# A change to a kernel

A Trainium2 kernel in raw Bass. Each change is traced through the code before it is run; then its result is given, and at the end why.

## The inputs

From the reference program:

~~~python
kernel_name = 'mk_adaln_d2_jaxref_r8_429ca6'
~~~

The reference program's inputs, by name, type and shape:

~~~text
L0_attn_x: float32 [32, 256, 128]
L0_attn_w_q: float32 [128, 128]
L0_attn_w_k: float32 [128, 128]
L0_attn_w_v: float32 [128, 128]
L0_attn_g_q: float32 [8]
L0_attn_g_k: float32 [8]
L0_attn_w_o: float32 [128, 128]
L0_attn_b_o: float32 [128]
L0_attn_gamma: float32 [128]
L0_attn_beta: float32 [128]
L0_ffn_controller: float32 [128, 32, 4]
L0_ffn_f1: float32 [128, 32, 4, 32]
L0_ffn_bias: float32 [32, 4, 32]
L0_ffn_f2: float32 [32, 4, 32, 128]
L0_c: float32 [32, 128]
L0_wmod: float32 [128, 768]
L1_attn_Wq: float32 [128, 128]
L1_attn_bq: float32 [128]
L1_attn_Wk: float32 [128, 128]
L1_attn_bk: float32 [128]
L1_attn_Wv: float32 [128, 128]
L1_attn_bv: float32 [128]
L1_attn_Wo: float32 [128, 128]
L1_attn_bo: float32 [128]
L1_ffn_w1_w: float32 [512, 128]
L1_ffn_w1_s: float32 [512]
L1_ffn_w2_w: float32 [512, 128]
L1_ffn_w2_s: float32 [512]
L1_ffn_h1_w: float32 [512, 512]
L1_ffn_h1_s: float32 [512]
L1_ffn_h2_w: float32 [512, 512]
L1_ffn_h2_s: float32 [512]
L1_ffn_w3_w: float32 [128, 512]
L1_ffn_w3_s: float32 [128]
L1_c: float32 [32, 128]
L1_wmod: float32 [128, 768]
~~~

## The kernel

This version passes the check below. Parts that the changes do not touch are left out, as marked.

~~~python
from contextlib import ExitStack
import numpy as np
import concourse.bass as bass
from concourse import mybir
F32 = mybir.dt.float32
F32R = mybir.dt.float32r
F16 = mybir.dt.float16
BF16 = mybir.dt.bfloat16
I32 = mybir.dt.int32
ALU = mybir.AluOpType
ACT = mybir.ActivationFunctionType
AX = mybir.AxisListType
P = 128
B = 32
T = 256
D = 128
TT = T // P
H = 16
# ... lines 19 to 28 left out
NORM_FLOOR = 1e-24
SPLIT_SCALE = 64.0
COLLAPSE, SHARPNESS = 0.27, 15.0
RSQRT_MAGIC = float(0x5F3759DF)
RSQRT_STEPS = 9
RSQRT_LEAD = 0.375
# ... lines 35 to 40 left out
def wait(eng, sem, n):
    if isinstance(n, int) and n <= 0:
        return
    eng.wait_ge(sem, n)
def keep_busy(nc, dst, ident16, n):
    for _ in range(n):
# ... lines 47 to 56 left out
    def sem(name):
        return dram["semaphores"].enter_context(nc.semaphore("s1_" + name))
    def sb(name, shape, dt=F32):
        return ctx.enter_context(nc.sbuf_tensor("s1_" + name, shape, dt))
    modcol, ident, wqk, bqk, small = (sbuf[k] for k in ("modcol", "ident", "wqk1", "bqk1", "small_scores"))
    squared, most, moved, step = map(sem, ("squared", "most", "moved", "step"))
    mod2, mod2max = sb("mod2", [P, 2, B]), sb("mod2max", [P, 2])
    w2, ones, b2 = sb("w2", [P, 2 * D]), sb("ones", [P, 1]), sb("b2", [1, 2 * D])
    terms, whead, bhead, h2 = sb("terms", [1, 2]), sb("whead", [1, 2 * H]), sb("bhead", [1, 2 * H]), sb("h2", [1, 4])
# ... lines 66 to 100 left out
    def sem(name):
        return dram["semaphores"].enter_context(nc.semaphore(name))
# ... lines 103 to 118 left out
    modcol = sbuf["modcol"]
# ... lines 120 to 140 left out
        def _(act):
            act.wait_ge(cond_loaded, 32)
            nc.scalar.activation(cond_tanh[:, :, :], cond[:, :, :], ACT.Tanh, scale=0.5).then_inc(tanh_ready, 1)
# ... lines 144 to 158 left out
        def _(pool):
            for what, value in dram["fills"]:
                last = nc.gpsimd.memset(what, value)
# ... lines 162 to 205 left out
    def sem(name):
        s = ctx.enter_context(nc.semaphore("a0_" + name))
        numbers.append(s.num)
        return s
    def sb(name, shape, dt=F32):
        return ctx.enter_context(nc.sbuf_tensor("a0_" + name, shape, dt))
    X, ident, ident16 = sbuf["X"], sbuf["ident"], sbuf["ident16"]
    vpad, probs = sbuf["vpad"], sbuf["probs"]
    wqk, wv, wo, gammacol, betacol, gqk = (sbuf[k] for k in ("wqk0", "wv0", "wo0", "gamma", "beta", "gqk"))
    minus_half, eps, biases = sbuf["minus_half"], sbuf["eps"], sbuf["biases"]
# ... lines 216 to 224 left out
    xhat, scaled, h, xn = (sb(n, [P, TT, D]) for n in ("xhat", "scaled", "h", "xn"))
# ... lines 226 to 235 left out
    unread = sb("unread", [P, 1])
# ... lines 237 to 244 left out
    stats1_done, moments1_done, vareps1_done, rstd1_done, xhat_done = map(sem, ("stats1", "moments1", "vareps1", "rstd1", "xhat"))
    scaled_done, h_done = sem("scaled"), sem("h")
    stats2_done, moments2_done, vareps2_done, rstd2_done, xn_done = map(sem, ("stats2", "moments2", "vareps2", "rstd2", "xn"))
    turned, hT_done, xnT_done, qk_psum, vl_psum = map(sem, ("turned", "hT", "xnT", "qk_psum", "vl_psum"))
    squares_done, norm2_done, newton, qkn_done, logits_done = map(sem, ("squares", "norm2", "newton", "qkn", "logits"))
    gate_in_done, gate_tanh_done, gates_done, values_done = map(sem, ("gate_in", "gate_tanh", "gates", "values"))
    hi_done, lo_done, stacks_done, qT_done, kT_done = map(sem, ("hi", "lo", "stacks", "qT", "kT"))
# ... lines 252 to 259 left out
    def tile(b, t):
        return X[:, bass.ds(b * TT + t, 1), :] if not isinstance(b, int) else X[:, b * TT + t:b * TT + t + 1, :]
# ... lines 262 to 304 left out
            def turn(n):
                pe.wait_ge(h_done, n + 1)
                pe.wait_ge(xn_done, n + 1)
                wait(pe, qT_done, n - 1)
                for i, src in enumerate((h, xn)):
                    for t in range(TT):
                        last = nc.tensor.transpose(PT[:, (i * TT + t) * P:(i * TT + t + 1) * P], src[:, t, :], ident[:, :])
                last.then_inc(turned, 1)
# ... lines 313 to 691 left out
        def _(pool):
            pool.sem_clear(range(min(numbers), max(numbers) + 1))
# ... lines 694 to 696 left out
CB_ = 8
NCHUNK = B // CB_
# ... lines 699 to 702 left out
HB = 4
def experts_0(nc, ctx, dram, sbuf, psum):
    def sem(name):
        return dram["semaphores"].enter_context(nc.semaphore("e_" + name))
    def sb(name, shape, dt=F32):
        return ctx.enter_context(nc.sbuf_tensor("e_" + name, shape, dt))
    X, ident, minus_half, eps = (sbuf[k] for k in ("X", "ident", "minus_half", "eps"))
# ... lines 710 to 712 left out
    stats, moments = sb("stats", [P, TT, 6]), sb("moments", [P, TT, 2])
    vareps, rstd = sb("vareps", [P, TT]), sb("rstd", [P, TT])
# ... lines 715 to 721 left out
    relued = [sb(f"relued{i}", [P, EB, CG]) for i in range(ROUNDS)]
# ... lines 723 to 728 stand in the diff
    bank = [psum[:, 512 * i:512 * (i + 1)] for i in range(8)]
    B_HT, B_TAKEN = bank[0][:, 0:T], bank[0][:, T:2 * T]
    B_SCORE, B_OUT = bank[1][:, 0:T], bank[1][:, T:2 * T]
# ... lines 732 to 734 left out
    stats_done, moments_done, vareps_done, rstd_done, centred_done, h_done = map(
        sem, ("stats", "moments", "vareps", "rstd", "centred", "h"))
    turned, turned_done, logits_psum, best_done, takenT_done = map(
        sem, ("turned", "turned_done", "logits_psum", "best", "takenT"))
# ... lines 739 to 762 left out
    with nc.Block() as block:
        @block.sync
        def _(sp):
            def load(n):
                wait(sp, mod_loaded, 16 * n)
                wait(sp, h_done, n - HB + 1)
                sp.dma_start(mod_norm[n % HB][:, :, :], rows_of(n, ROW_CB0, 2)).then_inc(mod_loaded, 16)
            def load_gates(m):
# ... lines 771 to 776 stand in the diff
            for n in range(HB, B):
# ... lines 778 to 783 stand in the diff
        def _(pe):
            def turn(i):
# ... lines 786 to 886 left out
            for i in range(STEPS):
# ... lines 888 to 899 left out
                    second_matrices(i, m, 2 * (s - 2))
# ... lines 901 to 906 stand in the diff
# ... lines 907 to 930 left out
        def _(act):
# ... lines 932 to 948 left out
            def relu(m, r):
# ... lines 950 to 955 stand in the diff
# ... lines 956 to 963 left out
                if s in (2, 3):
                    results_out(act, nc.scalar.copy, given_act, m, 2 * (s - 2) + 1, 2)
                if front(i - 1):
# ... lines 967 to 972 stand in the diff
                wait(pool, moments_done, n + 1)
                nc.gpsimd.tensor_tensor(vareps[:, :], moments[:, :, 1], eps[:, 0:TT], ALU.add).then_inc(vareps_done, 1)
                wait(pool, vareps_done, n + 1)
                wait(pool, h_done, n)
                nc.gpsimd.tensor_tensor(rstd[:, :], vareps[:, :], minus_half[:, 0:TT], ALU.pow).then_inc(rstd_done, 1)
# ... lines 978 to 983 stand in the diff
# ... lines 984 to 987 left out
                if s in QUARTERS:
# ... lines 989 to 994 stand in the diff
                wait(dve, moments_done, n)
                for t in range(TT):
                    last = nc.vector.bn_stats(stats[:, t, :], X[:, n * TT + t, :])
                last.then_inc(stats_done, 1)
# ... lines 999 to 1049 left out
            for i in range(STEPS):
# ... lines 1051 to 1068 left out
                if s in (2, 3):
# ... lines 1070 to 1078 stand in the diff
            sbuf["a1"][key] = dram["semaphores"].enter_context(nc.semaphore("a1_" + name))
        return sbuf["a1"][key]
    def sb(name, shape, dt=F32):
        if name not in sbuf["a1"]:
            sbuf["a1"][name] = ctx.enter_context(nc.sbuf_tensor("a1_" + name, shape, dt))
        return sbuf["a1"][name]
    X, ident, minus_half, eps, modcol = (sbuf[k] for k in ("X", "ident", "minus_half", "eps", "modcol"))
    vpad, wqk, wv, wo, bqk, bv, rope = (sbuf[k] for k in ("vpad1", "wqk1", "wv1", "wo1", "bqk1", "bv1", "rope"))
    mod_gate = [sb(f"mod_gate{i}", [P, 2, D]) for i in range(2)]
    stats, moments, vareps, rstd = sb("stats", [P, TT, 6]), sb("moments", [P, TT, 2]), sb("vareps", [P, TT]), sb("rstd", [P, TT])
    xhat, hT = sb("xhat", [P, TT, D]), [sb(f"hT{i}", [P, T]) for i in range(2)]
# ... lines 1090 to 1097 left out
    delta, unread = sb("delta", [P, TT, D]), sb("unread", [P, 1])
# ... lines 1099 to 1104 left out
    stats_done, moments_done, vareps_done, rstd_done, xhat_done = map(sem, ("stats", "moments", "vareps", "rstd", "xhat"))
    turned, hT_done, qk_psum, qk_done, v_psum, values_done = map(sem, ("turned", "hT", "qk_psum", "qk", "v_psum", "values"))
    by_cos_done, rope_products, rope_done, hi_done, stacks_done = map(sem, ("by_cos", "rope_products", "rope", "hi", "stacks"))
# ... lines 1108 to 1116 left out
    def tile(b, t):
        return X[:, bass.ds(b * TT + t, 1), :] if not isinstance(b, int) else X[:, b * TT + t:b * TT + t + 1, :]
# ... lines 1119 to 1127 left out
    if with_max:
# ... lines 1129 to 1132 left out
        max_psum, rowmax_done, max_hi, max_lo, max_turned, maxT_done, sel_loaded, sel_done = map(
# ... lines 1134 to 1140 stand in the diff
            sp.dma_start(mod_gate[p][:, :, :], gate_rows(n)).then_inc(mod_gate_loaded[p], 16)
# ... lines 1142 to 1150 left out
    def tensor(pe):
        def turn(n):
            pe.wait_ge(xhat_done, n + 1)
            wait(pe, values_done, n - 1)
            for t in range(TT):
                last = nc.tensor.transpose(PT[:, t * P:(t + 1) * P], xhat[:, t, :], ident[:, :])
            last.then_inc(turned, 1)
# ... lines 1158 to 1285 left out
        heads(B - 1, 1, G - 1)
# ... lines 1287 to 1293 stand in the diff
            dst = (kT if k == 1 else qT)[p]
            nc.scalar.copy(dst[:, 2:4, :].rearrange("p g k -> p (g k)"), PQ).then_inc(odd_out, 1)
# ... lines 1296 to 1315 left out
        stacks_out(0, 0, 3)
# ... lines 1317 to 1325 stand in the diff
            pool.wait_ge(moments_done, n + 1)
            nc.gpsimd.tensor_tensor(vareps[:, :], moments[:, :, 1], eps[:, 0:TT], ALU.add).then_inc(vareps_done, 1)
            pool.wait_ge(vareps_done, n + 1)
            wait(pool, xhat_done, n)
            nc.gpsimd.tensor_tensor(rstd[:, :], vareps[:, :], minus_half[:, 0:TT], ALU.pow).then_inc(rstd_done, 1)
# ... lines 1331 to 1348 left out
        norm(1)
        rotate(0)
# ... lines 1351 to 1358 stand in the diff
            for t in range(TT):
                last = nc.vector.bn_stats(stats[:, t, :], tile(n, t)[:, 0, :])
            last.then_inc(stats_done, 1)
            wait(dve, xhat_done, n)
# ... lines 1363 to 1367 left out
        def norm_b(n):
            dve.wait_ge(rstd_done, n + 1)
            wait(dve, turned, n)
            for t in range(TT):
                last = nc.vector.tensor_scalar(xhat[:, t, :], tile(n, t)[:, 0, :], moments[:, t, 0:1], rstd[:, t:t + 1], ALU.subtract, ALU.mult)
            last.then_inc(xhat_done, 1)
# ... lines 1374 to 1504 left out
        split(1)
        stepped(dve, 0, B - 1, 1, 14, step)
# ... lines 1507 to 1514 stand in the diff
            sbuf["a1"][key] = dram["semaphores"].enter_context(nc.semaphore("a1_" + name))
        return sbuf["a1"][key]
    def sb(name, shape, dt=F32):
        if name not in sbuf["a1"]:
            sbuf["a1"][name] = ctx.enter_context(nc.sbuf_tensor("a1_" + name, shape, dt))
        return sbuf["a1"][name]
    X, ident, ident16, minus_half, eps, modcol = (sbuf[k] for k in ("X", "ident", "ident16", "minus_half", "eps", "modcol"))
# ... lines 1522 to 1524 left out
    stats, moments, vareps, rstd = sb("stats", [P, TT, 6]), sb("moments", [P, TT, 2]), sb("vareps", [P, TT]), sb("rstd", [P, TT])
    xhat, hT = sb("xhat", [P, TT, D]), [sb(f"hT{i}", [P, T]) for i in range(2)]
# ... lines 1527 to 1535 left out
    unread = sb("unread", [P, 1])
# ... lines 1537 to 1543 left out
    stats_done, moments_done, vareps_done, rstd_done, xhat_done = map(sem, ("stats", "moments", "vareps", "rstd", "xhat"))
    turned, hT_done, qk_psum, qk_done, v_psum, values_done = map(sem, ("turned", "hT", "qk_psum", "qk", "v_psum", "values"))
    by_cos_done, rope_products, rope_done, hi_done, stacks_done = map(sem, ("by_cos", "rope_products", "rope", "hi", "stacks"))
# ... lines 1547 to 1555 left out
    def tile(b, t):
        return X[:, bass.ds(b * TT + t, 1), :] if not isinstance(b, int) else X[:, b * TT + t:b * TT + t + 1, :]
# ... lines 1558 to 1564 left out
    def there(b):
        return not isinstance(b, int) or 0 <= b < B
    def table(i, lo, hi):
# ... lines 1568 to 1574 stand in the diff
            wait(sp, wo_done, n - 1)
# ... lines 1576 to 1583 left out
    def tensor(pe):
        def turn(n):
            pe.wait_ge(xhat_done, n + 1)
            wait(pe, values_done, n - 1)
            wait(pe, qT_done, n - 1)
            for t in range(TT):
                last = nc.tensor.transpose(PT[:, t * P:(t + 1) * P], xhat[:, t, :], ident[:, :])
            last.then_inc(turned, 1)
# ... lines 1592 to 1660 left out
        def step(b, p):
            for pair in range(CHUNKS // 2):
# ... lines 1663 to 1684 left out
                if pair == 3:
                    if there(b - 1):
# ... lines 1687 to 1694 stand in the diff
            nc.scalar.copy(oT[:, :], PP[:, 0:T]).then_inc(oT_done, 1)
# ... lines 1696 to 1700 left out
        def step(b, p):
            for c in range(CHUNKS):
                if there(b):
                    prob(b, c)
# ... lines 1705 to 1714 stand in the diff
            wait(pool, rstd_done, n)
            pool.wait_ge(moments_done, n + 1)
            nc.gpsimd.tensor_tensor(vareps[:, :], moments[:, :, 1], eps[:, 0:TT], ALU.add).then_inc(vareps_done, 1)
            pool.wait_ge(vareps_done, n + 1)
            wait(pool, xhat_done, n)
            nc.gpsimd.tensor_tensor(rstd[:, :], vareps[:, :], minus_half[:, 0:TT], ALU.pow).then_inc(rstd_done, 1)
# ... lines 1721 to 1726 left out
        def gate(n, p):
# ... lines 1728 to 1730 left out
            pool.wait_ge(xhat_done, n + 1)
            nc.gpsimd.tensor_tensor(tiles(n), tiles(n), mod_gate[p][:, 1:2, :].broadcast_to([P, TT, D]),
                                    ALU.add).then_inc(x_biased, 1)
# ... lines 1734 to 1746 stand in the diff
            wait(dve, moments_done, n)
# ... lines 1748 to 1756 left out
        def norm_b(n):
            dve.wait_ge(rstd_done, n + 1)
            wait(dve, turned, n)
            for t in range(TT):
                last = nc.vector.tensor_scalar(xhat[:, t, :], tile(n, t)[:, 0, :], moments[:, t, 0:1], rstd[:, t:t + 1], ALU.subtract, ALU.mult)
            last.then_inc(xhat_done, 1)
# ... lines 1763 to 1800 left out
        def low(n, p):
            dve.wait_ge(hi_done, n + 1)
            nc.vector.tensor_tensor(kstack[p][:, :, 2:4, :], twice(1), kstack[p][:, :, 0:2, :], ALU.subtract)
            nc.vector.tensor_tensor(qstack[p][:, :, 1:4:2, :], twice(0), qstack[p][:, :, 0:4:2, :], ALU.subtract).then_inc(stacks_done, 1)
# ... lines 1805 to 1829 left out
        def step(b, p):
            if there(b + 2):
                turned_out(b + 2, p)
            if there(b - 2):
# ... lines 1834 to 1839 stand in the diff
                add_biases(b + 2)
            if there(b + 1):
                values(b + 1, 1 - p)
            if there(b + 2):
# ... lines 1844 to 1849 stand in the diff
                divide(b - 1)
# ... lines 1851 to 1853 left out
            if there(b + 1):
# ... lines 1855 to 1860 stand in the diff
    vpad = sbuf["vpad1"]
    zeroed = dram["semaphores"].enter_context(nc.semaphore("s1_zeroed"))
    with nc.Block() as block:
        @block.gpsimd
        def _(pool):
# ... lines 1866 to 1874 left out
        def _(dve):
            nc.vector.tensor_copy(sbuf["ident_r"][:, :], sbuf["ident"][:, :])
FT = 512
FTT = FT // P
FB = FT // T
NT = B * T // FT
# ... lines 1881 to 1889 stand in the diff
            sbuf["ffn"][key] = dram["semaphores"].enter_context(nc.semaphore("f_" + name))
        return sbuf["ffn"][key]
    def sb(name, shape, dt=F32):
# ... lines 1893 to 1911 stand in the diff
    tanh_done, gated_done = sem("tanh"), sem("gated")
    psum_done = [sem(f"psum{i}") for i in range(4)]
# ... lines 1914 to 1921 stand in the diff
        return ap[:, bass.ds(n * FB + i, 1)] if not isinstance(n, int) else ap[:, n * FB + i:n * FB + i + 1]
# ... lines 1923 to 1951 left out
    def tensor(pe):
# ... lines 1953 to 1958 left out
        def product(dst, layer, w0, k, first, last):
            parts = (hi, lo) if split else (full,)
            for i, part in enumerate(parts):
                ins = nc.tensor.matmul(dst, weights[:, w0:w0 + P], part[layer][:, k, :],
# ... lines 1963 to 1974 stand in the diff
            wait(pe, full_done[1], n * KH + (m - 1))
            first, second = pair(m)
# ... lines 1977 to 2003 left out
        def step(n):
# ... lines 2005 to 2007 left out
            for m in range(KH):
# ... lines 2009 to 2012 left out
                if m == 1 and norms:
                    turn(n + 2)
            for m in range(KH):
# ... lines 2016 to 2025 stand in the diff
    def scalar(act):
        def high(n, k):
            act.wait_ge(full_done[1], n * KH + (k + 1))
# ... lines 2029 to 2058 left out
        for m in range(KH):
            gate(0, m)
            if split:
# ... lines 2062 to 2081 stand in the diff
                low(1, n + 1, 0)
                low(1, n + 1, 1)
            if norms:
                low(0, n + 2, 0)
            if gated_next:
                low(1, n + 1, 2)
# ... lines 2088 to 2131 stand in the diff
            nc.vector.scalar_tensor_tensor(out=gated[:, m % 2, :], in0=tanh[:, m % 2, :], scalar=1.0, in1=pair(m)[0],
                                           op0=ALU.add, op1=ALU.mult).then_inc(gated_done, 1)
            dve.wait_ge(gated_done, n * KH + (m + 1))
# ... lines 2135 to 2144 left out
        def residual(n):
            dve.wait_ge(turned_back, n + 1)
            nc.vector.tensor_tensor(tiles(n), tiles(n), bank[6].rearrange("p (t d) -> p t d", t=FTT), ALU.add).then_inc(x_done, 1)
# ... lines 2148 to 2163 stand in the diff
                gate(n + 1, 2)
                gate(n + 1, 3)
            low(3, n, 1)
# ... lines 2167 to 2228 stand in the diff
            return ctx.enter_context(nc.sbuf_tensor(name, shape, dt))
        psum_all = ctx.enter_context(nc.psum_tensor("psum_all", [P, 8 * 512], F32))
        psum = psum_all[:, :]
        X = sb("X", [P, B * TT, D])
        sbuf = {
# ... lines 2234 to 2248 stand in the diff
        dram["out"], dram["out_stored"] = out_view, ctx.enter_context(nc.semaphore("out_stored"))
        dram["loads"] = [(sbuf["ident"][:, :], ins["ident"])]
        dram["fills"] = [(sbuf["minus_half"][:, :], -0.5), (sbuf["eps"][:, :], LN_EPS)]
        dram["fills"] += [(sbuf["biases"][:, i:i + 1], v) for i, v in enumerate((-COLLAPSE * SHARPNESS, 0.625, 0.3125))]
        dram["experts_loaded"], dram["ffn_loaded"] = ctx.enter_context(nc.semaphore("experts_loaded")), ctx.enter_context(nc.semaphore("ffn_loaded"))
# ... lines 2254 to 2266 left out
        with ExitStack() as layer:
            def sbe(name, shape, dt=F32):
                return layer.enter_context(nc.sbuf_tensor(name, shape, dt))
# ... lines 2270 to 2294 left out
            with ExitStack() as first:
                experts_0(nc, first, dram, sbuf, psum)
        with ExitStack() as layer:
# ... lines 2298 to 2322 stand in the diff
                    @block.sync
                    def _(sp):
                        either(sp, small, "sync", bounded, general)
                    @block.tensor
                    def _(pe):
                        either(pe, small, "tensor", bounded, general)
                    @block.scalar
                    def _(act):
                        either(act, small, "scalar", bounded, general)
                    @block.gpsimd
                    def _(pool):
                        either(pool, small, "gpsimd", bounded, general)
# ... lines 2335 to 2345 stand in the diff
                    def _(sp):
                        either(sp, fits, "sync", exact, general)
                    @block.tensor
                    def _(pe):
                        either(pe, fits, "tensor", exact, general)
                    @block.scalar
                    def _(act):
                        either(act, fits, "scalar", exact, general)
                    @block.gpsimd
                    def _(pool):
                        either(pool, fits, "gpsimd", exact, general)
                    @block.vector
                    def _(dve):
                        either(dve, fits, "vector", exact, general)
# ... lines 2360 to 2408 left out
    ins = {k: nc.dram_tensor(f"in_{k}", v.shape, mybir.dt.from_np(v.dtype), kind="ExternalInput").ap() for k, v in arrays.items()}
# ... lines 2410 to 2412 left out
~~~

## The check

Each version is built for the chip and then run in the instruction-level simulator with its race detector on. The run must end, and the outputs must be finite and agree with the reference within bounds. A version can fail by a data race, a semaphore race, a deadlock, NaN or inf, wrong values, a read of memory that it has not written, or a refusal by the build. The simulator fills memory that was never written with NaN and refuses most reads of bytes that still belong to an earlier tile. The race detector takes semaphore waits and drains, with what follows from them, as order. Queue order serves between TensorE's matmuls and transposes, except in the row-tile case below; on another engine it does not order a compute instruction's write after an earlier compute instruction's read, whatever the distance. It also counts as data races, when nothing orders them, two engines on one PSUM bank and 32-partition quadrant, reads included; two matmuls from different row tiles of one tiling mode into one bank and quadrant; and two Pool instructions in which different Q7 cores both read or both write the same 16 partitions, the cores being counted from each operand's start partition. A wait on an engine's compute instruction covers its earlier compute instructions. Most reads of SBUF or PSUM bytes last written under another tensor's name are refused, padding included.

## Change 1, to the kernel above

~~~diff
--- before.py
+++ after.py
@@ -723,6 +723,13 @@
     givenT = [sb(f"givenT{i}", [P, TG, D]) for i in range(4)]
     delta = [sb(f"delta{i}", [P, TT, D]) for i in range(2)]
     unread = sb("unread", [P, 1])
+    pieces = dram["check_pieces"]
+    piece = [sb(f"piece{i}", [P, CHECK]) for i in range(2)]
+    piece_r, lost_sums = sb("piece_r", [P, CHECK], F32R), sb("lost_sums", [P, len(pieces)])
+    worst, total = sb("worst", [P, 1]), sb("total", [1, 1])
+    piece_loaded = [sem(f"piece_loaded{i}") for i in range(2)]
+    piece_rounded, piece_compared, piece_summed = map(sem, ("piece_rounded", "piece_compared", "piece_summed"))
+    worst_done, worst_turned, total_done = map(sem, ("worst", "worst_turned", "total"))
     tie_parts, part_rows = sb("tie_parts", [P, GT], BF16), sb("part_rows", [P, P], BF16)
     sent = [s[:, :].rearrange("p (s g) -> p s g", g=CG) for s in slots]
     given = [s[:, :].rearrange("p (g s) -> p g s", s=SLOTS) for s in slots]
@@ -771,6 +778,10 @@
                 wait(sp, delta_done, m * CB_)
                 for j in range(CB_):
                     sp.dma_start(gates[:, j, :], rows_of(m * CB_ + j, ROW_GB0, 1)).then_inc(gates_loaded, 16)
+            def load_piece(k):
+                if 0 <= k < len(pieces):
+                    wait(sp, piece_summed, k - 1)
+                    sp.dma_start(piece[k % 2][:, :], pieces[k]).then_inc(piece_loaded[k % 2], 16)
             for n in range(HB):
                 load(n)
             load_gates(0)
@@ -778,6 +789,7 @@
                 if n % CB_ == 0 and n >= 3 * CB_:
                     load_gates(n // CB_ - 2)
                 load(n)
+                load_piece(n - HB - 1)
             for m in range(NCHUNK - 2, NCHUNK):
                 load_gates(m)
         @block.tensor
@@ -901,6 +913,9 @@
                 if s in QUARTERS:
                     turn_back(m, 4 * (s - 4))
                     turn_back(m, 4 * (s - 4) + 1)
+                if m == NCHUNK - 1 and s == 5:
+                    wait(pe, worst_done, 1)
+                    nc.tensor.matmul(bank[7][0:1, 0:P], worst[:, :], ident[:, :], start=True, stop=True).then_inc(worst_turned, 1)
                 if i in HALVED:
                     send_half(i, 0)
                 if front(i):
@@ -950,6 +965,14 @@
                 wait(act, inner_done, m * ROUNDS + (r + 1))
                 wait(act, given_psum, (m - 1) * ROUNDS + (r + 1))
                 nc.scalar.activation(relued[r][:, :, :], inner[r % 2][:, :, :], ACT.Relu).then_inc(relued_done, 1)
+            def round_piece(k):
+                wait(act, piece_loaded[k % 2], 16 * (k // 2 + 1))
+                wait(act, piece_compared, k)
+                nc.scalar.copy(piece_r[:, :], piece[k % 2][:, :]).then_inc(piece_rounded, 1)
+            def sum_piece(k):
+                wait(act, piece_compared, k + 1)
+                nc.scalar.activation(piece[k % 2][:, :], piece[k % 2][:, :], ACT.Abs,
+                                     accum_out=lost_sums[:, k:k + 1]).then_inc(piece_summed, 1)
             for i in range(STEPS):
                 m, s = back(i)
                 if i <= B:
@@ -967,6 +990,10 @@
                     sent_out(i - 1)
                 if s in QUARTERS:
                     turned_out(act, nc.scalar.copy, givenT_act, m, 4 * (s - 4) + 3)
+                if 0 <= i - 2 < len(pieces):
+                    sum_piece(i - 2)
+                if 0 <= i - 1 < len(pieces):
+                    round_piece(i - 1)
         @block.gpsimd
         def _(pool):
             def root(n):
@@ -978,6 +1005,10 @@
             def residual(n):
                 wait(pool, delta_done, n + 1)
                 nc.gpsimd.tensor_tensor(tiles(n), tiles(n), delta[n % 2][:, :, :], ALU.add).then_inc(x_done, 1)
+            def compare_piece(k):
+                wait(pool, piece_rounded, k + 1)
+                nc.gpsimd.tensor_tensor(piece[k % 2][:, :], piece[k % 2][:, :], piece_r[:, :].bitcast(F32),
+                                        ALU.subtract).then_inc(piece_compared, 1)
             for n in range(3):
                 root(n)
             for i in range(STEPS):
@@ -989,6 +1020,8 @@
                     residual(m * CB_ + 2 * (s - 4))
                 if front(i + 3):
                     root(i + 3)
+                if 0 <= i - 1 < len(pieces):
+                    compare_piece(i - 1)
         @block.vector
         def _(dve):
             def centre(n):
@@ -1070,9 +1103,18 @@
                     results_out(dve, nc.vector.tensor_copy, given_dve, m, 2 * (s - 2) + 1, 0)
                 if front(i + 3):
                     centre(i + 3)
+                if i == len(pieces) + 2:
+                    wait(dve, piece_summed, len(pieces))
+                    nc.vector.tensor_reduce(worst[:, :], lost_sums[:, :], AX.X, ALU.max).then_inc(worst_done, 1)
+                if m == NCHUNK - 1 and s == 6:
+                    wait(dve, worst_turned, 1)
+                    nc.vector.tensor_reduce(total[:, :], bank[7][0:1, 0:P], AX.X, ALU.max).then_inc(total_done, 1)
+                if m == NCHUNK - 1 and s == 7:
+                    wait(dve, total_done, 1)
+                    nc.vector.tensor_scalar(sbuf["exact_weights"][:, :], total[:, :], EXACT_BELOW, None, ALU.is_le)
 SMALL_SCORE = 40.0
 STACK_ORDER = (1, 0, 3, 2)
-def attention_1(nc, ctx, dram, sbuf, psum, with_max):
+def attention_1(nc, ctx, dram, sbuf, psum, with_max, ffn_opening):
     def sem(name):
         key = "sem_" + name
         if key not in sbuf["a1"]:
@@ -1134,7 +1176,6 @@
             sem, ("max_psum", "rowmax", "max_hi", "max_lo", "max_turned", "maxT", "sel_loaded", "sel"))
     def table(i, lo, hi):
         return rope[:, i, :, lo:hi].unsqueeze(2).broadcast_to([P, TT, 2 * H, hi - lo])
-    round_piece, compare_piece, sum_piece = weight_check(nc, dram, sbuf)
     def sync(sp):
         def load_gate(n, p):
             wait(sp, x_done, n - 1)
@@ -1287,7 +1328,13 @@
         turn_sums(B - 1)
         turn_heads(B - 1)
         project_out(B - 1)
+        ffn_opening["tensor"](pe)
     def scalar(act):
+        def round_weights(act, i):
+            if i == 0:
+                act.wait_ge(dram["ffn_loaded"], 16 * len(dram["ffn_loads"]))
+            part = slice(i * WEIGHTS // PIECES, (i + 1) * WEIGHTS // PIECES)
+            nc.scalar.copy(sbuf["weights_r"][:, part], sbuf["weights"][:, part])
         def stacks_out(n, p, k):
             act.wait_ge(stacks_psum, n * 4 + (STACK_ORDER.index(k) + 1))
             wait(act, scores_ready, n * CHUNKS - CHUNKS)
@@ -1317,9 +1364,7 @@
         stepped(act, 0, B - 1, 1, 14, step)
         oT_out(B - 1)
         for i in range(PIECES):
-            round_piece(act, i)
-        for i in range(PIECES):
-            sum_piece(act, i)
+            round_weights(act, i)
     def gpsimd(pool):
         def norm(n):
             wait(pool, rstd_done, n)
@@ -1351,8 +1396,7 @@
         norm(2)
         rotate(1)
         stepped(pool, 0, B - 1, 1, 14, step)
-        for i in range(PIECES):
-            compare_piece(pool, i)
+        ffn_opening["gpsimd"](pool)
     def vector(dve):
         def norm_a(n):
             wait(dve, moments_done, n)
@@ -1507,8 +1551,9 @@
         sums_out(B - 1)
         divide(B - 1)
         residual(B - 1, 1)
+        ffn_opening["vector"](dve)
     return {"sync": sync, "tensor": tensor, "scalar": scalar, "gpsimd": gpsimd, "vector": vector}
-def attention_1_bounded(nc, ctx, dram, sbuf, psum):
+def attention_1_bounded(nc, ctx, dram, sbuf, psum, ffn_opening):
     def sem(name):
         key = "sem_" + name
         if key not in sbuf["a1"]:
@@ -1568,7 +1613,6 @@
         return rope[:, i, :, lo:hi].unsqueeze(2).broadcast_to([P, TT, 2 * H, hi - lo])
     def every(eng, step):
         stepped(eng, -3, B + 1, 4, 12, step)
-    round_piece, compare_piece, sum_piece = weight_check(nc, dram, sbuf)
     def sync(sp):
         def load_gate(n, p):
             wait(sp, x_biased, n - 1)
@@ -1687,8 +1731,15 @@
                         project_out(b - 1, 1 - p)
                     if there(b + 3):
                         turn(b + 3)
+                    elif b in (B - 1, B):
+                        ffn_opening["turn"](pe, b - (B - 1))
         every(pe, step)
     def scalar(act):
+        def round_weights(act, i):
+            if i == 0:
+                act.wait_ge(dram["ffn_loaded"], 16 * len(dram["ffn_loads"]))
+            part = slice(i * WEIGHTS // PIECES, (i + 1) * WEIGHTS // PIECES)
+            nc.scalar.copy(sbuf["weights_r"][:, part], sbuf["weights"][:, part])
         def oT_out(n):
             act.wait_ge(heads_turned, n + 1)
             wait(act, projected, n)
@@ -1705,10 +1756,7 @@
                 if c == 5 and there(b - 1):
                     oT_out(b - 1)
             if isinstance(b, int) and 0 <= b < PIECES:
-                round_piece(act, b)
-            if isinstance(b, int) and b >= B:
-                for i in range(2 * (b - B), 2 * (b - B) + 2):
-                    sum_piece(act, i)
+                round_weights(act, b)
         every(act, step)
     def gpsimd(pool):
         def norm(n):
@@ -1734,13 +1782,15 @@
         def step(b, p):
             if there(b + 3):
                 norm(b + 3)
+            elif b == B - 1:
+                ffn_opening["norm"](pool, 0)
+            elif b == B:
+                ffn_opening["low"](pool, 0)
+                ffn_opening["norm"](pool, 1)
             if there(b + 2):
                 rotate(b + 2)
             if there(b):
                 gate(b, p)
-            if isinstance(b, int) and B - 3 <= b <= B:
-                for i in {B - 3: (0,), B - 2: (1,), B: (2, 3)}.get(b, ()):
-                    compare_piece(pool, i)
         every(pool, step)
     def vector(dve):
         def norm_a(n):
@@ -1834,6 +1884,8 @@
                 residual(b - 2)
             if there(b + 3):
                 norm_a(b + 3)
+            elif b in (B - 1, B):
+                ffn_opening["norm_a"](dve, b - (B - 1))
             if there(b - 1):
                 sums_out(b - 1)
             if there(b + 2):
@@ -1844,6 +1896,8 @@
                 cosines(b + 2)
             if there(b + 3):
                 norm_b(b + 3)
+            elif b in (B - 1, B):
+                ffn_opening["norm_b"](dve, b - (B - 1))
             if there(b + 1):
                 keys_out(b + 1, 1 - p)
             if there(b - 1):
@@ -1855,6 +1909,9 @@
                 queries_out(b + 1, 1 - p)
             if there(b + 2):
                 low(b + 2, p)
+            elif b == B - 1:
+                ffn_opening["scales_out"](dve)
+                ffn_opening["modulate"](dve, 0, True)
         every(dve, step)
     return {"sync": sync, "tensor": tensor, "scalar": scalar, "gpsimd": gpsimd, "vector": vector}
 def attention_1_setup(nc, ctx, dram, sbuf, psum):
@@ -1881,9 +1938,97 @@
 HID = 512
 KH = HID // P
 EXACT_BELOW = 0.0
+CHECK = 256
 PIECES = 4
 W1, W2, H1, H2, W3, WEIGHTS = 0, HID, 2 * HID, 2 * HID + KH * HID, 2 * HID + 2 * KH * HID, 2 * HID + 2 * KH * HID + KH * D
-def ffn_1(nc, ctx, dram, sbuf, psum, split):
+def ffn_1_opening(nc, ctx, dram, sbuf, psum):
+    def sem(name):
+        sbuf["ffn"]["sem_" + name] = dram["semaphores"].enter_context(nc.semaphore("f_" + name))
+        return sbuf["ffn"]["sem_" + name]
+    def sb(name, shape, dt=F32):
+        sbuf["ffn"][name] = ctx.enter_context(nc.sbuf_tensor("ffn_" + name, shape, dt))
+        return sbuf["ffn"][name]
+    X, ident, minus_half, eps, modcol = (sbuf[k] for k in ("X", "ident", "minus_half", "eps", "modcol"))
+    scales, raw, out_scale = (sbuf[k] for k in ("scales", "raw_scales", "out_scale"))
+    stats, moments, vareps, rstd = sb("stats", [P, FTT, 6]), sb("moments", [P, FTT, 2]), sb("vareps", [P, FTT]), sb("rstd", [P, FTT])
+    xhat, unread = sb("xhat", [P, FTT, D]), sb("unread", [P, 1])
+    full, hi, lo = sb("full0", [P, 1, FT]), sb("hi0", [P, 1, FT], F32R), sb("lo0", [P, 1, FT], F32R)
+    stats_done, moments_done, vareps_done, rstd_done, xhat_done, turned = map(
+        sem, ("stats", "moments", "vareps", "rstd", "xhat", "turned"))
+    full_done, hi_done, lo_done, psum_done = map(sem, ("full0", "hi0", "lo0", "psum0"))
+    turned_psum = psum[:, 6 * 512:7 * 512]
+    def tile(n, t):
+        return X[:, bass.ds(n * FTT + t, 1), :][:, 0, :] if not isinstance(n, int) else X[:, n * FTT + t, :]
+    def col(ap, n, i):
+        return ap[:, bass.ds(n * FB + i, 1)] if not isinstance(n, int) else ap[:, n * FB + i:n * FB + i + 1]
+    def scales_out(dve):
+        dve.wait_ge(dram["ffn_loaded"], 16 * len(dram["ffn_loads"]))
+        nc.vector.tensor_scalar(scales[:, 0, :], raw[:, 0, :], 0.5, None, ALU.mult)
+        nc.vector.scalar_tensor_tensor(out=scales[:, 1, :], in0=raw[:, 0, :], scalar=0.5, in1=raw[:, 1, :], op0=ALU.mult, op1=ALU.mult)
+        nc.vector.tensor_copy(scales[:, 2:4, :], raw[:, 2:4, :])
+        nc.vector.tensor_scalar(out_scale[:, :], modcol[:, 4, :], raw[:, 4, 0:1], None, ALU.mult)
+    def norm_a(dve, n):
+        wait(dve, moments_done, n)
+        for t in range(FTT):
+            last = nc.vector.bn_stats(stats[:, t, :], tile(n, t))
+        last.then_inc(stats_done, 1)
+        wait(dve, xhat_done, n)
+        dve.wait_ge(stats_done, n + 1)
+        nc.vector.memset(unread[:, :], 0.0)
+        for t in range(FTT):
+            last = nc.vector.bn_aggr(moments[:, t, :], stats[:, t, :])
+        last.then_inc(moments_done, 1)
+    def norm(pool, n):
+        wait(pool, rstd_done, n)
+        pool.wait_ge(moments_done, n + 1)
+        nc.gpsimd.tensor_tensor(vareps[:, :], moments[:, :, 1], eps[:, 0:FTT], ALU.add).then_inc(vareps_done, 1)
+        pool.wait_ge(vareps_done, n + 1)
+        wait(pool, xhat_done, n)
+        nc.gpsimd.tensor_tensor(rstd[:, :], vareps[:, :], minus_half[:, 0:FTT], ALU.pow).then_inc(rstd_done, 1)
+    def norm_b(dve, n):
+        dve.wait_ge(rstd_done, n + 1)
+        wait(dve, turned, n)
+        for t in range(FTT):
+            last = nc.vector.tensor_scalar(xhat[:, t, :], tile(n, t), moments[:, t, 0:1], rstd[:, t:t + 1], ALU.subtract, ALU.mult)
+        last.then_inc(xhat_done, 1)
+    def turn(pe, n):
+        pe.wait_ge(xhat_done, n + 1)
+        wait(pe, full_done, n)
+        for t in range(FTT):
+            last = nc.tensor.transpose(turned_psum[:, t * P:(t + 1) * P], xhat[:, t, :], ident[:, :])
+        last.then_inc(turned, 1)
+    def modulate(dve, n, split):
+        dve.wait_ge(turned, n + 1)
+        wait(dve, psum_done, n * KH)
+        for i in range(FB):
+            last = nc.vector.tensor_scalar(full[:, 0, i * T:(i + 1) * T], turned_psum[:, i * T:(i + 1) * T],
+                                           col(modcol[:, 2, :], n, i), col(modcol[:, 3, :], n, i), ALU.mult, ALU.add)
+        last.then_inc(full_done, 1)
+        if split:
+            dve.wait_ge(full_done, n + 1)
+            nc.vector.tensor_copy(hi[:, 0, :], full[:, 0, :]).then_inc(hi_done, 1)
+    def low(pool, n):
+        pool.wait_ge(hi_done, n + 1)
+        pool.wait_ge(full_done, n + 1)
+        wait(pool, psum_done, n * KH)
+        nc.gpsimd.tensor_tensor(lo[:, 0, :], full[:, 0, :], hi[:, 0, :].bitcast(F32), ALU.subtract).then_inc(lo_done, 1)
+    def tensor(pe):
+        turn(pe, 0)
+        turn(pe, 1)
+    def gpsimd(pool):
+        norm(pool, 0)
+        low(pool, 0)
+        norm(pool, 1)
+    def vector(dve):
+        scales_out(dve)
+        norm_a(dve, 0)
+        norm_b(dve, 0)
+        modulate(dve, 0, True)
+        norm_a(dve, 1)
+        norm_b(dve, 1)
+    return {"scales_out": scales_out, "norm_a": norm_a, "norm": norm, "norm_b": norm_b, "turn": turn, "modulate": modulate,
+            "low": low, "tensor": tensor, "gpsimd": gpsimd, "vector": vector}
+def ffn_1(nc, ctx, dram, sbuf, psum, split, opening):
     def sem(name):
         key = "sem_" + name
         if key not in sbuf["ffn"]:
@@ -1893,19 +2038,15 @@
         if name not in sbuf["ffn"]:
             sbuf["ffn"][name] = ctx.enter_context(nc.sbuf_tensor("ffn_" + name, shape, dt))
         return sbuf["ffn"][name]
-    X, ident, minus_half, eps, modcol = (sbuf[k] for k in ("X", "ident", "minus_half", "eps", "modcol"))
+    X, ident = sbuf["X"], sbuf["ident"]
     scales, out_scale = sbuf["scales"], sbuf["out_scale"]
     weights = sbuf["weights_r"] if split else sbuf["weights"]
-    stats, moments, vareps, rstd = sb("stats", [P, FTT, 6]), sb("moments", [P, FTT, 2]), sb("vareps", [P, FTT]), sb("rstd", [P, FTT])
-    xhat, unread = sb("xhat", [P, FTT, D]), sb("unread", [P, 1])
     tanh, gated = sb("tanh", [P, 2, FT]), sb("gated", [P, 2, FT])
     y = sb("y", [P, FT])
     full = [sb(f"full{i}", [P, KH if i else 1, FT]) for i in range(4)]
     hi = [sb(f"hi{i}", [P, KH if i else 1, FT], F32R) for i in range(4)]
     lo = [sb(f"lo{i}", [P, KH if i else 1, FT], F32R) for i in range(4)]
     bank = [psum[:, 512 * i:512 * (i + 1)] for i in range(8)]
-    stats_done, moments_done, vareps_done, rstd_done, xhat_done, turned = map(
-        sem, ("stats", "moments", "vareps", "rstd", "xhat", "turned"))
     full_done = [sem(f"full{i}") for i in range(4)]
     hi_done, lo_done = [sem(f"hi{i}") for i in range(4)], [sem(f"lo{i}") for i in range(4)]
     lo_dve = [sem(f"lo_dve{i}") for i in range(4)]
@@ -1914,8 +2055,6 @@
     y_done, turned_back, x_done = sem("y"), sem("turned_back"), sem("x_done")
     blocks = [1, KH, KH, KH]
     sums = [KH, KH, KH, 1]
-    def tile(n, t):
-        return X[:, bass.ds(n * FTT + t, 1), :][:, 0, :] if not isinstance(n, int) else X[:, n * FTT + t, :]
     def tiles(n):
         return X[:, bass.ds(n * FTT, FTT), :] if not isinstance(n, int) else X[:, n * FTT:(n + 1) * FTT, :]
     def col(ap, n, i):
@@ -1963,12 +2102,8 @@
                                        start=first and i == 0, stop=last and i == len(parts) - 1)
             return ins
         def turn(n):
-            pe.wait_ge(xhat_done, n + 1)
-            wait(pe, full_done[0], n)
             wait(pe, x_done, n - 3)
-            for t in range(FTT):
-                last = nc.tensor.transpose(bank[6][:, t * P:(t + 1) * P], xhat[:, t, :], ident[:, :])
-            last.then_inc(turned, 1)
+            opening["turn"](pe, n)
         def gates(n, m):
             if m == 0:
                 value_ready(0, n, 0)
@@ -2016,10 +2151,8 @@
                 hidden(2, n, H2, m)
                 if m == 1 and not first:
                     turn_back(n - 1)
-        turn(0)
         for m in range(KH):
             gates(0, m)
-        turn(1)
         stepped_tiles(pe, step)
         last_layer(NT - 1)
         turn_back(NT - 1)
@@ -2062,20 +2195,13 @@
                 high(0, m)
         stepped_tiles(act, step)
     def gpsimd(pool):
-        def norm(n):
-            wait(pool, rstd_done, n)
-            pool.wait_ge(moments_done, n + 1)
-            nc.gpsimd.tensor_tensor(vareps[:, :], moments[:, :, 1], eps[:, 0:FTT], ALU.add).then_inc(vareps_done, 1)
-            pool.wait_ge(vareps_done, n + 1)
-            wait(pool, xhat_done, n)
-            nc.gpsimd.tensor_tensor(rstd[:, :], vareps[:, :], minus_half[:, 0:FTT], ALU.pow).then_inc(rstd_done, 1)
         def low(layer, n, k):
             if split:
                 make_low(pool, nc.gpsimd.tensor_tensor, layer, n, k)
         def step(n):
             gated_next, norms = not is_last(n, 1), not is_last(n, 2)
             if norms:
-                norm(n + 2)
+                opening["norm"](pool, n + 2)
             low(2, n, 0)
             low(2, n, 2)
             if gated_next:
@@ -2088,44 +2214,14 @@
                 low(1, n + 1, 3)
             low(3, n, 0)
             low(3, n, 2)
-        norm(0)
-        low(0, 0, 0)
-        norm(1)
         for k in range(KH):
             low(1, 0, k)
         low(0, 1, 0)
         stepped_tiles(pool, step)
     def vector(dve):
-        def norm_a(n):
-            wait(dve, moments_done, n)
-            for t in range(FTT):
-                last = nc.vector.bn_stats(stats[:, t, :], tile(n, t))
-            last.then_inc(stats_done, 1)
-            wait(dve, xhat_done, n)
-            dve.wait_ge(stats_done, n + 1)
-            nc.vector.memset(unread[:, :], 0.0)
-            for t in range(FTT):
-                last = nc.vector.bn_aggr(moments[:, t, :], stats[:, t, :])
-            last.then_inc(moments_done, 1)
-        def norm_b(n):
-            dve.wait_ge(rstd_done, n + 1)
-            wait(dve, turned, n)
-            for t in range(FTT):
-                last = nc.vector.tensor_scalar(xhat[:, t, :], tile(n, t), moments[:, t, 0:1], rstd[:, t:t + 1], ALU.subtract, ALU.mult)
-            last.then_inc(xhat_done, 1)
         def low(layer, n, k):
             if split:
                 make_low(dve, nc.vector.tensor_tensor, layer, n, k)
-        def modulate(n):
-            dve.wait_ge(turned, n + 1)
-            wait(dve, psum_done[0], n * KH)
-            for i in range(FB):
-                last = nc.vector.tensor_scalar(full[0][:, 0, i * T:(i + 1) * T], bank[6][:, i * T:(i + 1) * T],
-                                               col(modcol[:, 2, :], n, i), col(modcol[:, 3, :], n, i), ALU.mult, ALU.add)
-            last.then_inc(full_done[0], 1)
-            if split:
-                dve.wait_ge(full_done[0], n + 1)
-                nc.vector.tensor_copy(hi[0][:, 0, :], full[0][:, 0, :]).then_inc(hi_done[0], 1)
         def gate(n, m):
             dve.wait_ge(tanh_done, n * KH + (m + 1))
             wait(dve, full_done[1], n * KH + (m - 1))
@@ -2148,16 +2244,16 @@
         def step(n):
             first, gated_next, norms = isinstance(n, int) and n == 0, not is_last(n, 1), not is_last(n, 2)
             if norms:
-                norm_a(n + 2)
+                opening["norm_a"](dve, n + 2)
             low(2, n, 1)
             if norms:
-                norm_b(n + 2)
+                opening["norm_b"](dve, n + 2)
             low(2, n, 3)
             if gated_next:
                 gate(n + 1, 0)
                 gate(n + 1, 1)
             if norms:
-                modulate(n + 2)
+                opening["modulate"](dve, n + 2, split)
             if not first:
                 y_out(n - 1)
             if gated_next:
@@ -2167,62 +2263,13 @@
             if not first:
                 residual(n - 1)
             low(3, n, 3)
-        norm_a(0)
-        norm_b(0)
-        modulate(0)
-        norm_a(1)
-        norm_b(1)
         for m in range(KH):
             gate(0, m)
-        modulate(1)
+        opening["modulate"](dve, 1, split)
         stepped_tiles(dve, step)
         y_out(NT - 1)
         residual(NT - 1)
     return {"sync": sync, "tensor": tensor, "scalar": scalar, "gpsimd": gpsimd, "vector": vector}
-def weight_check(nc, dram, sbuf):
-    weights, weights_r, lost, lost_sums = (sbuf[k] for k in ("weights", "weights_r", "lost", "lost_sums"))
-    rounded, compared, summed = (dram[k] for k in ("rounded", "compared", "summed"))
-    def piece(i):
-        return slice(i * WEIGHTS // PIECES, (i + 1) * WEIGHTS // PIECES)
-    def round_piece(act, i):
-        if i == 0:
-            act.wait_ge(dram["ffn_loaded"], 16 * len(dram["ffn_loads"]))
-        nc.scalar.copy(weights_r[:, piece(i)], weights[:, piece(i)]).then_inc(rounded, 1)
-    def compare_piece(pool, i):
-        pool.wait_ge(rounded, i + 1)
-        wait(pool, summed, i - 1)
-        nc.gpsimd.tensor_tensor(lost[:, i % 2, :], weights[:, piece(i)], weights_r[:, piece(i)].bitcast(F32),
-                                ALU.subtract).then_inc(compared, 1)
-    def sum_piece(act, i):
-        act.wait_ge(compared, i + 1)
-        nc.scalar.activation(lost[:, i % 2, :], lost[:, i % 2, :], ACT.Abs, accum_out=lost_sums[:, i:i + 1]).then_inc(summed, 1)
-    return round_piece, compare_piece, sum_piece
-def ffn_1_setup(nc, ctx, dram, sbuf, psum):
-    def sem(name):
-        return dram["semaphores"].enter_context(nc.semaphore("s2_" + name))
-    def sb(name, shape, dt=F32):
-        return ctx.enter_context(nc.sbuf_tensor("s2_" + name, shape, dt))
-    ident, scales, raw, lost_sums = (sbuf[k] for k in ("ident", "scales", "raw_scales", "lost_sums"))
-    moved, reduced, worst_done = map(sem, ("moved", "reduced", "worst"))
-    worst, total = sb("worst", [P, 1]), sb("total", [1, 1])
-    with nc.Block() as block:
-        @block.tensor
-        def _(pe):
-            pe.wait_ge(worst_done, 1)
-            nc.tensor.matmul(psum[0:1, 0:P], worst[:, :], ident[:, :], start=True, stop=True).then_inc(moved, 1)
-        @block.vector
-        def _(dve):
-            dve.wait_ge(dram["summed"], PIECES)
-            nc.vector.tensor_reduce(worst[:, :], lost_sums[:, :], AX.X, ALU.max).then_inc(worst_done, 1)
-            dve.wait_ge(dram["ffn_loaded"], 16 * len(dram["ffn_loads"]))
-            nc.vector.tensor_scalar(scales[:, 0, :], raw[:, 0, :], 0.5, None, ALU.mult)
-            nc.vector.scalar_tensor_tensor(out=scales[:, 1, :], in0=raw[:, 0, :], scalar=0.5, in1=raw[:, 1, :], op0=ALU.mult, op1=ALU.mult)
-            nc.vector.tensor_copy(scales[:, 2:4, :], raw[:, 2:4, :])
-            nc.vector.tensor_scalar(sbuf["out_scale"][:, :], sbuf["modcol"][:, 4, :], raw[:, 4, 0:1], None, ALU.mult)
-            dve.wait_ge(moved, 1)
-            nc.vector.tensor_reduce(total[:, :], psum[0:1, 0:P], AX.X, ALU.max).then_inc(reduced, 1)
-            dve.wait_ge(reduced, 1)
-            nc.vector.tensor_scalar(sbuf["exact_weights"][:, :], total[:, :], EXACT_BELOW, None, ALU.is_le)
 def adaln_program(nc, ins, out):
     with ExitStack() as ctx:
         def sb(name, shape, dt=F32):
@@ -2234,15 +2281,17 @@
             "X": X, "ident": sb("ident", [P, P]), "ident16": sb("ident16", [P, P], F16),
             "modcol": sb("modcol", [P, 5, B]), "minus_half": sb("minus_half", [P, 8]),
             "eps": sb("eps", [P, 8]), "biases": sb("biases", [P, 3]),
-            "small_scores": sb("small_scores", [1, 1], I32),
+            "small_scores": sb("small_scores", [1, 1], I32), "exact_weights": sb("exact_weights", [1, 1], I32),
         }
+        check_pieces = [ins[k][:, lo:lo + CHECK] for k, n in (("w1", HID), ("w2", HID), ("h1", KH * HID), ("h2", KH * HID), ("w3", KH * D))
+                        for lo in range(0, n, CHECK)]
         x_view = ins["x"].rearrange("b (t p) d -> p (b t) d", p=P)
         out_view = out.rearrange("b (t p) d -> p (b t) d", p=P)
         table = nc.dram_tensor("modulation_table", [B, ROWS, D], F32, kind="Internal").ap()
         dram = {
             "x": x_view, "table": table,
             "condT": [ins["c0T"], ins["c1T"]], "wmod": [ins["wmod0"], ins["wmod1"]],
-            "bo": [ins["bo0"], ins["bo1"]],
+            "bo": [ins["bo0"], ins["bo1"]], "check_pieces": check_pieces,
         }
         dram["semaphores"] = ctx
         dram["first_x_loaded"] = [ctx.enter_context(nc.semaphore(f"first_x_loaded{n}")) for n in range(FIRST)]
@@ -2298,25 +2347,23 @@
             def sb2(name, shape, dt=F32):
                 return layer.enter_context(nc.sbuf_tensor(name, shape, dt))
             sbuf["weights"], sbuf["weights_r"] = sb2("weights", [P, WEIGHTS]), sb2("weights_r", [P, WEIGHTS], F32R)
-            sbuf["raw_scales"], sbuf["lost_sums"] = sb2("raw_scales", [P, 5, KH]), sb2("lost_sums", [P, PIECES])
-            for name in ("rounded", "compared", "summed"):
-                dram[name] = ctx.enter_context(nc.semaphore("weights_" + name))
+            sbuf["raw_scales"] = sb2("raw_scales", [P, 5, KH])
             sbuf["scales"], sbuf["out_scale"] = sb2("scales", [P, 4, KH]), sb2("out_scale", [P, B])
-            sbuf["exact_weights"], sbuf["ffn"] = sb2("exact_weights", [1, 1], I32), {}
+            sbuf["ffn"] = {}
             dram["ffn_loads"] = [(sbuf["weights"][:, lo:hi], ins[k]) for k, lo, hi in (
                 ("w1", W1, W2), ("w2", W2, H1), ("h1", H1, H2), ("h2", H2, W3), ("w3", W3, WEIGHTS))]
             dram["ffn_loads"] += [(sbuf["raw_scales"][:, :, :].rearrange("p i k -> p (i k)"), ins["scales"])]
+            ffn_opening = ffn_1_opening(nc, layer, dram, sbuf, psum)
             with ExitStack() as part:
                 def sb1(name, shape, dt=F32):
                     return part.enter_context(nc.sbuf_tensor(name, shape, dt))
                 sbuf["vpad1"] = [sb1(f"vpad1_{i}", [P, TT, H, 32]) for i in range(2)]
                 sbuf["sel"], sbuf["sel_loaded"] = sb1("sel", [P, H, P], F32R), sb1("sel_loaded", [P, H, P])
                 sbuf["ident_r"] = sb1("ident_r", [P, P], F32R)
-                sbuf["lost"] = sb1("lost", [P, 2, WEIGHTS // PIECES])
                 small = sbuf["small_scores"]
                 sbuf["a1"], dram["sel"] = {}, ins["sel"]
-                general = attention_1(nc, part, dram, sbuf, psum, True)
-                bounded = attention_1_bounded(nc, part, dram, sbuf, psum)
+                general = attention_1(nc, part, dram, sbuf, psum, True, ffn_opening)
+                bounded = attention_1_bounded(nc, part, dram, sbuf, psum, ffn_opening)
                 with ExitStack() as first:
                     attention_1_setup(nc, first, dram, sbuf, psum)
                 with nc.Block() as block:
@@ -2335,11 +2382,9 @@
                     @block.vector
                     def _(dve):
                         either(dve, small, "vector", bounded, general)
-            with ExitStack() as first:
-                ffn_1_setup(nc, first, dram, sbuf, psum)
             with ExitStack() as part:
-                general = ffn_1(nc, part, dram, sbuf, psum, False)
-                exact = ffn_1(nc, part, dram, sbuf, psum, True)
+                general = ffn_1(nc, part, dram, sbuf, psum, False, ffn_opening)
+                exact = ffn_1(nc, part, dram, sbuf, psum, True, ffn_opening)
                 fits = sbuf["exact_weights"]
                 with nc.Block() as block:
                     @block.sync
~~~

### Trace

1. Hunks in order.
- experts_0 gains `piece` (2 x [P,256]), `piece_r`, `lost_sums`, `worst`, `total` and eight semaphores.
- SP gains `load_piece`; PE a matmul into bank 7; ACT `round_piece`/`sum_piece`; Pool `compare_piece`; DVE two reductions and the `exact_weights` write.
- attention_1 and attention_1_bounded drop `weight_check`, get `round_weights`, and call `ffn_opening` at the tail (bank 6, `f_` semaphores).
- `ffn_1_opening` is new; ffn_1 loses its own norm, turn and modulate and its first tiles.
- `weight_check` and `ffn_1_setup` go; `exact_weights` moves to the outer dictionary; `lost` goes.

2. Piece count. Widths are 512, 512, 2048, 2048 and 512, so with 256 per piece there are 2+2+8+8+2 = 22. SP calls `load_piece(n - HB - 1)` for n = 4..31, k = -1..26, and the guard keeps 0..21. ACT and Pool use k = i-1, and ACT sums k = i-2, ending at i = 23. Every piece is loaded, compared and summed once.

3. Are the two slots safe? Take k = 0: the DMA goes to slot 0, `piece_loaded[0]` reaches 16, and round 0 waits 16. Pool waits `piece_rounded` 1 and subtracts in place; ACT waits `piece_compared` 1 and takes Abs in place. Load 2 waits `piece_summed` 1. For k = 10, round waits 16*6 = 96 on slot 0, and load 10 waited for 9 sums, which includes piece 8. For k = 21, slot 1 waits 16*11 = 176, the full total of that semaphore. Only one DMA per semaphore is in flight, which the Trainium skill asks for on DMA semaphores. `piece_r` is rewritten by round k after `piece_compared >= k`. No gap is left in this chain.

4. Can the chain deadlock? ACT at step i needs piece i-1, issued after `load(i + 4)`, which waits `h_done` >= i+1, that is h(0..i). Pool's `root(i + 3)` at step i itself waits `h_done` >= i+3, so h runs ahead of that demand. `load_piece(18)` now precedes `load_gates(1)` and waits 17 sums, finished at ACT step 18. `load_piece(19)` follows `load_gates(1)`, which waits `delta_done` 8; gates for chunk 1 are consumed at its own quarter steps, so chunk 0's deltas come before that. The exact `back(i)` is left out, but with 8 fronts per chunk these lie some steps before ACT step 20. No cycle shows.

5. The reductions. DVE at i = 24 waits `piece_summed` 22, met by ACT step 23, and all 22 columns of `lost_sums` are written by then. PE waits `worst_done`. The matmul has a [128,1] fp32 stationary and a [128,128] moving operand, output [1,128], one bank: legal. DVE waits `worst_turned`, then `total_done` before the int32 write. Operands are legal. The block's end stands between that write and the readers of `exact_weights`, as it did for the old setup block.

6. Is bank 7 free at m = 3, s = 5? Lines 732 to 734 and 786 to 886, which name the other banks, are left out. The fronts are over and the second matrices belong to s = 2, 3, but `turn_back` and its evacuations are live. If bank 7 is in the turn-back rotation, an ACT or DVE read could meet this write, and `start=True` clears the bits of that bank and quadrant. The printed lines neither show nor exclude it; it remains open.

7. Space. Experts grows by 3 KiB and about 100 bytes; its total is not printed. Beside the second attention, `lost` frees 2*1408*4 = 11264 bytes, while the opening takes 8192 for `xhat`, `full0`, `hi0`, `lo0` plus under 200. That part shrinks. In the ffn part the same tensors only move outward. Semaphores grow by two: eight new, six gone.

8. Names shared between opening and ffn_1. Opening stores `sbuf["ffn"]["full0"]`, `"hi0"`, `"lo0"` and `"sem_full0"`, `"sem_psum0"` and so on. ffn_1 asks for `full{i}`, `hi{i}`, `psum{i}` and finds those keys, so the same tensors and counters serve both phases. `sbuf["ffn"] = {}` precedes the opening, and `scales`, `raw_scales`, `out_scale` are set before it.

9. General tail by hand. DVE: `norm_a(0)`, moments 1; Pool: rstd 1; DVE: xhat 1; PE: `turn(0)`, turned 1; DVE: full 1, hi 1; Pool: lo 1. `norm_a(1)` waits moments 1 and xhat 1; Pool's `norm(1)` follows `low(0)`, rstd 2; `norm_b(1)` waits turned 1; `turn(1)` waits full 1; turned 2. X read by `norm_a` was written earlier on DVE: the semaphore round trips through Pool in attention order batches 0 to 3 long before. On bank 6, `turn(0)` waits the new xhat, covering earlier DVE reads, and `project_out(B-1)` comes after `oT_out`, covering ACT's.

10. Bounded tail by hand. At b = B-1 = 31, `there(34)` is false, so Pool runs `norm(0)`, DVE `norm_a(0)` and `norm_b(0)`, PE `turn(0)` at pair 3, then DVE `scales_out` and `modulate(0)`. At b = 32 Pool runs `low(0)` then `norm(1)`, and `norm_b(1)` and `turn(1)` sit in the positions of the former b+3 calls. The order of waits among engines matches those calls; `modulate(0)` needs only PE's step 31. b = 33 does nothing of this kind. No cycle.

11. Bank 6 there. Attention still scores at b = 31, and turns heads and projects at b = 31 and 32. The map of banks (in 1537 to 1543) is left out. The old `turn` waits `values_done` and `qT_done`, so PT shares with value and query outputs, whose last DVE reads belong to step 30, before xhat 1. If PT lies in bank 6, it closes; if bank 6 holds scores or heads, a race would follow. Not decidable from print.

12. Into ffn_1. PE starts at `gates(0, m)`; DVE runs `gate(0, m)`, then `modulate(1)` waiting turned 2 and `psum_done` 4. Pool's `low(0, 1, 0)` takes `lo_done` to its second count. In the unsplit variant `hi` and `lo` counts stay at 1 unread, and the block's end orders opening `low` before `modulate(1)` rewrites `full0`. `scales` are written before the block's end, then read. `turn(n)` keeps its x_done wait. The former waits on `rounded`, `compared` and `summed` go with their increments.

13. Forecast. Every printed chain closes. The riskiest access is the opening's transpose into bank 6 while attention_1_bounded still runs; `pe.wait_ge(xhat_done, n + 1)` orders the earlier DVE reads. The bank 7 matmul comes next. If either bank has an unseen user, a data race is met first. A pass is likelier.

Verdict before the run: it passes the check (chance of passing: 70 in 100).

### Result

The version passed the check. It also gave the right result on a Trainium2 chip.

## Why change 1 passed

A near version failed with a semaphore race:

~~~text
SemaphoreRace: SP (I-3473) increments semaphore 168:e_piece_loaded from 16 to 32 and is not ordered after Activation (I-6228)'s wait for it >= 16, which can be met by SP (I-3469) (incremented it to 16) and also by this update: on hardware the wait may pass after either.
~~~

From that version to this one:

~~~diff
--- before.py
+++ after.py
@@ -728,6 +728,6 @@
     piece_r, lost_sums = sb("piece_r", [P, CHECK], F32R), sb("lost_sums", [P, len(pieces)])
     worst, total = sb("worst", [P, 1]), sb("total", [1, 1])
-    piece_loaded, piece_rounded, piece_compared, piece_summed = map(
-        sem, ("piece_loaded", "piece_rounded", "piece_compared", "piece_summed"))
+    piece_loaded = [sem(f"piece_loaded{i}") for i in range(2)]
+    piece_rounded, piece_compared, piece_summed = map(sem, ("piece_rounded", "piece_compared", "piece_summed"))
     worst_done, worst_turned, total_done = map(sem, ("worst", "worst_turned", "total"))
     tie_parts, part_rows = sb("tie_parts", [P, GT], BF16), sb("part_rows", [P, P], BF16)
@@ -782,5 +782,5 @@
                 if 0 <= k < len(pieces):
                     wait(sp, piece_summed, k - 1)
-                    sp.dma_start(piece[k % 2][:, :], pieces[k]).then_inc(piece_loaded, 16)
+                    sp.dma_start(piece[k % 2][:, :], pieces[k]).then_inc(piece_loaded[k % 2], 16)
             for n in range(HB):
                 load(n)
@@ -967,5 +967,5 @@
                 nc.scalar.activation(relued[r][:, :, :], inner[r % 2][:, :, :], ACT.Relu).then_inc(relued_done, 1)
             def round_piece(k):
-                wait(act, piece_loaded, 16 * (k + 1))
+                wait(act, piece_loaded[k % 2], 16 * (k // 2 + 1))
                 wait(act, piece_compared, k)
                 nc.scalar.copy(piece_r[:, :], piece[k % 2][:, :]).then_inc(piece_rounded, 1)
~~~

The place most easily broken is the prefetch of check pieces. `wait(sp, piece_summed, k - 1)` asks for a count of -1 for k = 0 and of 0 for k = 1, and `wait` returns at once for `n <= 0`. Loads 0 and 1 can therefore both be in flight, and later loads also run one ahead of the sums.

In the near version both increment one `piece_loaded`. ACT's wait for 16 can then be met by the second DMA's increments, while `piece[0]` is not fully landed. The message says this: SP (I-3473) raises `e_piece_loaded` from 16 to 32, unordered after ACT's wait for >= 16. From the values, those are load 1 and round 0.

This version has `piece_loaded[k % 2]` and waits `16 * (k // 2 + 1)`. Load 2 is the next user of semaphore 0. It waits for one sum, and sum 0 follows compare 0, which follows round 0, which follows the wait for 16. So each increment comes after the wait on the previous value of its own semaphore; the last is 176 for piece 21.

The rule is in the message. The Trainium skill's DMA page gives the chip's side: engines finish separately, so increments of two DMAs in flight can fill one count, and each in-flight slot needs its own semaphore. The near version on a chip: not run.

The trace in hindsight. The forecast was right. Step 3 decided it: it found one DMA in flight per semaphore and closed the slot chain with 16, 96 and 176, all of which recount. It did not spell out that loads 0 and 1 overlap, which is why one shared semaphore fails.

Steps 6 and 11 rested on left-out lines for the users of bank 7 and bank 6, and step 4 partly on the left-out `back(i)`. The result settles these for the checker: no bank conflict, no deadlock. The experts' space, unprinted in step 7, also fits. The run on the chip gave the right result.

To carry over. When a change prefetches by DMA into alternating buffers, check whether a second load can be issued with no order after the wait on the first one's count and none after the increments which that wait counts. If so, give each buffer its own semaphore, or make the issuing engine wait for the earlier count before the next load, as `load` does with `wait(sp, mod_loaded, 16 * n)`; with own semaphores, the load that reuses a semaphore must be ordered after the earlier wait on it or after the increments which that wait counted.
